# A change to a kernel

A Trainium2 kernel in raw Bass. Each change is traced through the code before it is run; then its result is given, and at the end why.

## The inputs

From the reference program:

~~~python
kernel_name = 'mk_xattn_ffn_d1_seqx_r4_5a819e'
~~~

The reference program's inputs, by name, type and shape:

~~~text
x: float32 [128, 128, 256]
ctx_1024: float32 [128, 128, 256]
L0_xattn_Wq: float32 [256, 256]
L0_xattn_bq: float32 [256]
L0_xattn_Wk: float32 [256, 256]
L0_xattn_bk: float32 [256]
L0_xattn_Wv: float32 [256, 256]
L0_xattn_bv: float32 [256]
L0_xattn_rel_emb: float32 [16, 249]
L0_ffn_gate_w: float32 [16, 256]
L0_ffn_Wg: float32 [16, 512, 256]
L0_ffn_Wu: float32 [16, 512, 256]
L0_ffn_Wd: float32 [16, 256, 512]
L0_ffn_Ws_g: float32 [512, 256]
L0_ffn_Ws_u: float32 [512, 256]
L0_ffn_Ws_d: float32 [256, 512]
~~~

## The kernel

This version passes the check below. Parts that the changes do not touch are left out, as marked.

~~~python
import concourse.bass as bass
from concourse import mybir
from contextlib import ExitStack
B, S, D = 128, 128, 256
H = 16
DK = D // H
E = 16
F = 512
CAP = S * 2 // E
P = 128
DC = D // P
FC = F // P
G = 4
GH = H // G
VW = DK + 1
# ... lines 16 to 18 left out
RELS = 2 * S - 1
# ... lines 20 to 24 left out
AX = mybir.AxisListType
def head_of(group, j):
    return (j // 2) * (H // 2) + 2 * group + j % 2
def wait(eng, sem, n):
    if not (isinstance(n, int) and n <= 0):
        eng.wait_ge(sem, n)
def count(eng, n):
    if not isinstance(n, int):
        eng.compute_val(n)
# ... lines 34 to 45 stand in the diff
    return not isinstance(b, int) or b < n
def attention_phase(nc, sem, x, ctx_in, wq, wk, wv, bq, bk, bv, rel, gate, x1_d, xn_d, lg_d):
    with ExitStack() as ctx:
        def sb(name, shape, dt=fp32):
            return ctx.enter_context(nc.sbuf_tensor(name, shape, dt))
        def pb(name, shape):
            return ctx.enter_context(nc.psum_tensor(name, shape, fp32))
        ident = sb("a_ident", [P, P])
        flip = sb("flip", [P, P])
        wq_s = sb("wq_s", [P, DC, D])
        wk_s = sb("wk_s", [P, DC, D])
        wv_s = sb("wv_s", [P, DC, D])
        gate_s = sb("gate_s", [P, DC, E])
        bq_s = sb("bq_s", [P, DC])
        bk_s = sb("bk_s", [P, DC])
        bv_row = sb("bv_row", [1, D])
        bv_all = sb("bv_all", [P, D])
        bias_in = sb("bias_in", [P, H, S])
        nbias = sb("nbias", [P, G, GH, S])
        parity = sb("parity", [P, 2])
        ppow = sb("ppow", [P, 1])
# ... lines 67 to 73 stand in the diff
        rs1 = [sb(f"rs1{s}", [P, 2]) for s in range(2)]
        xcT = [sb(f"xcT{s}", [P, 4, P]) for s in range(2)]
        qm = [sb(f"qm{s}", [P, DC, 2, P]) for s in range(2)]
        kT = [sb(f"kT{s}", [P, DC, P]) for s in range(2)]
        v1 = [sb(f"v1{s}", [P, H, VW]) for s in range(2)]
        sc = [sb(f"sc{s}", [P, G, GH, S]) for s in range(2)]
        nmax = [sb(f"nmax{s}", [P, G, GH]) for s in range(2)]
        pr = [sb(f"pr{s}", [P, G, GH, S]) for s in range(2)]
        pT = [sb(f"pT{s}", [P, G, GH, S]) for s in range(2)]
        rinv = [sb(f"rinv{s}", [P, H]) for s in range(2)]
        att = [sb(f"att{s}", [P, D]) for s in range(2)]
        x1 = [sb(f"x1{s}", [P, D]) for s in range(2)]
        st2 = [sb(f"st2{s}", [P, 6]) for s in range(2)]
        mv2 = [sb(f"mv2{s}", [P, 2]) for s in range(2)]
# ... lines 88 to 98 stand in the diff
        flip_made = sem("flip_made")
        flipped = sem("flipped")
        const_pool = sem("const_pool")
        const_dve = sem("const_dve")
        x_ld = [sem(f"x_ld{s}") for s in range(2)]
        c_ld = [sem(f"c_ld{s}") for s in range(2)]
        xb_done = sem("xb_done")
        stats1 = sem("stats1")
        var1 = sem("var1")
        eps1 = sem("eps1")
        rstd1 = sem("rstd1")
        xn_done = sem("xn_done")
        t_done = sem("t_done")
        xcT_done = sem("xcT_done")
        qk_done = sem("qk_done")
        v_done = sem("v_done")
        q_done = sem("q_done")
        kT_done = sem("kT_done")
        v1_done = sem("v1_done")
        s_done = sem("s_done")
        max_done = sem("max_done")
        exp_done = sem("exp_done")
        pt_done = sem("pt_done")
        pT_done = sem("pT_done")
        av_done = sem("av_done")
        rinv_done = sem("rinv_done")
        att_done = sem("att_done")
        x1_done = sem("x1_done")
# ... lines 127 to 130 left out
        x2_done = sem("x2_done")
        x2t_done = sem("x2t_done")
        x2T_done = sem("x2T_done")
        lgp_done = sem("lgp_done")
        lg_done = sem("lg_done")
        x1_st = [sem(f"x1_st{s}") for s in range(2)]
# ... lines 137 to 143 stand in the diff
            n_const = 0
            for dst, src in ((wq_s, wq), (wk_s, wk), (wv_s, wv)):
                sp.dma_start(dst[:, :, :], src.rearrange("(c p) n -> p c n", p=P)).then_inc(const_ld, 16)
            sp.dma_start(gate_s[:, :, :], gate.rearrange("(c p) n -> p c n", p=P)).then_inc(const_ld, 16)
            with nc.allow_non_contiguous_dma(reason="a bias vector is spread over the partitions once"):
                sp.dma_start(bq_s[:, :], bq.rearrange("(c p) -> p c", p=P)).then_inc(const_ld, 16)
                sp.dma_start(bk_s[:, :], bk.rearrange("(c p) -> p c", p=P)).then_inc(const_ld, 16)
            sp.dma_start(bv_row[:, :], bv.rearrange("(a n) -> a n", a=1)).then_inc(const_ld, 16)
            for h in range(H):
                win = bass.AP(rel.tensor, h * RELS, [[1, P], [1, S]])
                sp.dma_start(bias_in[:, h, :], win).then_inc(const_ld, 16)
# ... lines 155 to 196 stand in the diff
        @block.gpsimd
        def _(pool):
            pool.memset(ident[:, :], 0.0).then_inc(ident0, 1)
            pool.memset(flip[:, :], 0.0).then_inc(ident0, 1)
            pool.memset(parity[:, :], 0.0).then_inc(par0, 1)
            pool.memset(ppow[:, :], -0.5)
            pool.memset(epsc[:, :], EPS)
# ... lines 204 to 206 left out
            pool.affine_select(out=ident[:, :], in_=ident[:, :], compare_op=ALU.not_equal, fill=1.0,
                               base=0, pattern=[[-1, P]], channel_multiplier=1).then_inc(const_pool, 1)
            pool.wait_ge(const_ld, 16 * (7 + H))
# ... lines 210 to 249 stand in the diff
            pe.wait_ge(const_pool, 1)
            pe.wait_ge(flip_made, 1)
            for g in range(G):
                for j in range(GH):
                    last = pe.matmul(s_ps[g][:, j, :], flip[:, :], bias_in[:, head_of(g, j), :], start=True, stop=True)
# ... lines 255 to 311 stand in the diff
                if g == 0:
# ... lines 313 to 420 stand in the diff
                dve.memset(v1[s][:, :, DK:VW], 1.0).then_inc(const_dve, 1)
            dve.wait_ge(const_pool, 2)
            dve.wait_ge(par0, 1)
            blocks = ident[:, :].rearrange("p (a j d) -> p j a d", j=2, d=DK)
            for j in range(2):
                dve.tensor_reduce(parity[:, j:j + 1], blocks[:, j, :, :], AX.XY, ALU.add).then_inc(const_dve, 1)
            dve.wait_ge(const_dve, 4)
            dve.tensor_scalar(parity[:, :], parity[:, :], -float(DK) ** -0.5, None, ALU.mult).then_inc(const_dve, 1)
            dve.wait_ge(const_ld, 16 * (7 + H))
            dve.wait_ge(flipped, 1)
            for g in range(G):
                last = dve.tensor_copy(nbias[:, g, :, :], s_ps[g][:, :, :])
# ... lines 433 to 519 stand in the diff
        tot = sb("r_sum", [P, S])
        inv = sb("r_inv", [P, S])
        place = sb("r_place", [P, E, CAP], u32)
# ... lines 523 to 530 left out
        step = sem("r_step")
        exp_done = sem("r_exp_done")
# ... lines 533 to 536 left out
        def _(sp):
            sp.dma_start(raw[:, :, :], lg_d[:, :, :]).then_inc(lg_ld, 16)
        @block.gpsimd
        def _(pool):
            pool.memset(ident[:, :], 0.0).then_inc(zeroed, 1)
            pool.iota(first_row[:, :], pattern=[[0, 1]], base=0, channel_multiplier=S).then_inc(rows_made, 1)
            pool.wait_ge(zeroed, 1)
            pool.affine_select(out=ident[:, :], in_=ident[:, :], compare_op=ALU.not_equal, fill=1.0,
                               base=0, pattern=[[-1, P]], channel_multiplier=1).then_inc(ident_made, 1)
# ... lines 546 to 552 stand in the diff
            pe.wait_ge(places, 1)
            for half in range(HALF):
                last = pe.transpose(idx_ps[:, half, :], place_f[:, half * P:(half + 1) * P], ident[:, :])
# ... lines 556 to 575 stand in the diff
            dve.wait_ge(step, 5 + E)
            for e in range(E):
                dve.max_index(place[:, e, 0:8], wts[:, e, 0:8], score[:, e, :]).then_inc(step, 1)
            for e in range(E):
                dve.match_replace(rest[:, e, :], wts[:, e, 0:8], score[:, e, :], -1.0).then_inc(step, 1)
            dve.wait_ge(step, 5 + 3 * E)
            for e in range(E):
                dve.max(wts[:, e, 8:16], rest[:, e, :]).then_inc(step, 1)
            dve.wait_ge(step, 5 + 4 * E)
            for e in range(E):
                dve.max_index(place[:, e, 8:16], wts[:, e, 8:16], rest[:, e, :]).then_inc(step, 1)
            dve.wait_ge(rows_made, 1)
            dve.wait_ge(step, 5 + 5 * E)
# ... lines 589 to 591 left out
            dve.tensor_scalar(gidx[:, :], place_f[:, :], first_row_f[:, :], None, ALU.add)
            dve.wait_ge(turned, 1)
            dve.tensor_copy(idx_col[:, :, :], idx_ps[:, :, :])
def expert_phase(nc, sem, xn_rows, wg, wu, wd, gidx, wts, eo_d):
    Q = 4
    R = CAP // Q
    N = R * P
    with ExitStack() as ctx:
        def sb(name, shape, dt=fp32):
            return ctx.enter_context(nc.sbuf_tensor(name, shape, dt))
        def pb(name, shape):
            return ctx.enter_context(nc.psum_tensor(name, shape, fp32))
        ident = sb("e_ident", [P, P])
        raw = [sb(f"e_raw{k}", [P, DC * F]) for k in range(3)]
# ... lines 606 to 654 left out
        def rounds(n, s):
            return n // 2 + 1 if isinstance(n, int) else (n - s) // 2 + 1
# ... lines 657 to 665 left out
            def body(e, es, q):
                n = Q * e + q
                sp.wait_ge(ya_done, n + 1)
                sp.wait_ge(yb_done, n + 1)
                sp.dma_start(eo_d[:, e, q * R:(q + 1) * R, :], yo[q % 2][:, :, :]).then_inc(y_st[q % 2], 16)
                if q > 0 and below(e, E - 2):
                    load_weight(e + 2, q - 1)
# ... lines 673 to 676 left out
        def _(pool):
            pool.memset(ident[:, :], 0.0).then_inc(ident0, 1)
# ... lines 679 to 686 left out
            def gather(n, e, es, q):
                ready, used = count(pool, e + 1), count(pool, n - 1)
                pool.wait_ge(ident_made, 1)
                if q == 0:
                    pool.wait_ge(idx_done, ready)
                wait(pool, xt_done, used)
# ... lines 693 to 700 left out
            def body(e, es, q):
                n = Q * e + q
                if q == 1 and below(e, E - 1):
                    indices(e + 1, 1 - es)
                if q < Q - 2:
                    gather(n + 2, e, es, q + 2)
                elif below(e, E - 1):
                    gather(n + 2, e + 1, 1 - es, q + 2 - Q)
                for f in range(FC):
                    ready, used = count(pool, FC * n + f + 1), count(pool, n - 1)
                    pool.wait_ge(hhi_done, ready)
                    if f == 0:
                        wait(pool, y_done, used)
                    pool.tensor_tensor(hlo[q % 2][:, f, :], hid[f % 2][:, :], hhi[q % 2][:, f, :].bitcast(fp32),
                                       ALU.subtract).then_inc(hlo_done, 1)
# ... lines 716 to 753 left out
            def body(e, es, q):
                n = Q * e + q
                up(n, e, es, q, 0)
                if q > 0:
                    down(n - 1, es, q - 1)
                elif at_least(e, 1):
                    down(n - 1, 1 - es, Q - 1)
                up(n, e, es, q, 1)
                if below(e, E - 1) or q < Q - 1:
                    slots_T(n + 1, (q + 1) % Q)
                up(n, e, es, q, 2)
                up(n, e, es, q, 3)
# ... lines 766 to 768 left out
        def _(act):
# ... lines 770 to 773 left out
            def out_half(n, e, es, q):
# ... lines 775 to 778 left out
                for r in range(R // 2):
                    last = act.activation(yo[q % 2][:, r, :], y_ps[:, r, :], ACT.Copy,
                                          scale=w_e[es][:, q * R + r:q * R + r + 1])
# ... lines 782 to 792 left out
            def body(e, es, q):
                n = Q * e + q
                hidden(n, q, 0)
                hidden_hi(n, q, 0)
                if q > 0:
                    out_half(n - 1, e, es, q - 1)
                elif at_least(e, 1):
                    out_half(n - 1, e - 1, 1 - es, Q - 1)
                hidden(n, q, 1)
                hidden_hi(n, q, 1)
                if below(e, E - 1) or q < Q - 1:
                    slots_hi(n + 1, (q + 1) % Q)
                hidden(n, q, 2)
                hidden_hi(n, q, 2)
                hidden(n, q, 3)
                hidden_hi(n, q, 3)
# ... lines 809 to 844 left out
            def body(e, es, q):
                n = Q * e + q
                product(n, q, 0)
                if q > 0:
                    out_half(n - 1, e, es, q - 1)
                elif at_least(e, 1):
                    out_half(n - 1, e - 1, 1 - es, Q - 1)
                product(n, q, 1)
                if below(e, E - 1) or q < Q - 1:
                    slots_lo(n + 1, (q + 1) % Q)
                product(n, q, 2)
                product(n, q, 3)
                if below(e, E - 1):
                    if q == 0:
                        shares(e + 1, 1 - es)
                    else:
                        weight_parts(e + 1, 1 - es, q - 1)
            steps(dve, body)
            out_half(E * Q - 1, E - 1, 1, Q - 1)
def shared_phase(nc, sem, xn_d, x1_d, sg, su, sd, idx_col, eo_d, out):
    Q = 4
# ... lines 866 to 868 left out
    with ExitStack() as ctx:
        def sb(name, shape, dt=fp32):
            return ctx.enter_context(nc.sbuf_tensor(name, shape, dt))
        def pb(name, shape):
            return ctx.enter_context(nc.psum_tensor(name, shape, fp32))
        ident = sb("s_ident", [P, P])
        tok_i = sb("s_tok_i", [P, S], u32)
        tok = sb("s_tok", [P, S])
        raw = [sb(f"s_raw{k}", [P, DC * F]) for k in range(3)]
# ... lines 878 to 901 left out
        x_ld = [sem(f"s_x_ld{s}") for s in range(2)]
# ... lines 903 to 925 left out
        def rounds(n, s):
            return n // 2 + 1 if isinstance(n, int) else (n - s) // 2 + 1
        eo_v = eo_d.rearrange("b (h e) r d -> (e r) h b d", h=HALF)
        @block.sync
        def _(sp):
            def load(n, s):
                rows = bass.ds(n * Q, Q)
# ... lines 933 to 944 left out
            def body(n, s):
                sp.wait_ge(o_done, n + 1)
                sp.dma_start(out[bass.ds(n * Q, Q)].rearrange("b t d -> t b d"), yo[s][:, :, :]).then_inc(o_st[s], 16)
                if below(n, STEPS - 2):
                    load(n + 2, s)
# ... lines 950 to 953 left out
        def _(pool):
# ... lines 955 to 959 left out
            def body(n, s):
                for f in range(FC):
                    ready, used = count(pool, FC * n + f + 1), count(pool, n - 1)
                    pool.wait_ge(hhi_done, ready)
                    if f == 0:
                        wait(pool, y_done, used)
                    pool.tensor_tensor(hlo[s][:, f, :], hid[f % 2][:, :], hhi[s][:, f, :].bitcast(fp32),
                                       ALU.subtract).then_inc(hlo_done, 1)
            steps(pool, body)
        @block.tensor
        def _(pe):
            pe.wait_ge(ident_made, 1)
            def tokens_T(n, s):
                pe.wait_ge(x_ld[s], 16 * rounds(n, s))
# ... lines 974 to 991 left out
            def down(n, s):
                pe.wait_ge(hlo_done, FC * (n + 1))
                pe.wait_ge(eo_ld[s], 16 * HALF * rounds(n, s))
# ... lines 995 to 1008 left out
            def body(n, s):
                up(n, s, 0)
                if at_least(n, 1):
                    down(n - 1, 1 - s)
                up(n, s, 1)
                if below(n, STEPS - 1):
                    tokens_T(n + 1, 1 - s)
                up(n, s, 2)
                up(n, s, 3)
# ... lines 1018 to 1020 left out
        def _(act):
            def tokens_hi(n, s):
                act.wait_ge(xt_done, n + 1)
                wait(act, gu_done, FC * (n - 1))
                act.activation(xhi[s][:, :, :], x_ps[:, :, :], ACT.Copy).then_inc(xhi_done, 1)
# ... lines 1026 to 1029 left out
            def hidden_hi(n, s, f):
# ... lines 1031 to 1033 left out
                act.activation(hhi[s][:, f, :], hid[f % 2][:, :], ACT.Copy).then_inc(hhi_done, 1)
            tokens_hi(0, 0)
            def body(n, s):
                hidden(n, s, 0)
                hidden_hi(n, s, 0)
                hidden(n, s, 1)
                hidden_hi(n, s, 1)
                if below(n, STEPS - 1):
                    tokens_hi(n + 1, 1 - s)
                hidden(n, s, 2)
                hidden_hi(n, s, 2)
                hidden(n, s, 3)
                hidden_hi(n, s, 3)
            steps(act, body)
        @block.vector
        def _(dve):
            for k in range(3):
                dve.wait_ge(w_ld[k], 16)
                dve.tensor_copy(whi[k][:, :], raw[k][:, :]).then_inc(whi_done, 1)
                dve.wait_ge(whi_done, k + 1)
                dve.tensor_tensor(wlo[k][:, :], raw[k][:, :], whi[k][:, :].bitcast(fp32),
                                  ALU.subtract).then_inc(wlo_done, 1)
# ... lines 1056 to 1058 left out
            def tokens_lo(n, s):
                dve.wait_ge(xhi_done, n + 1)
                wait(dve, gu_done, FC * (n - 1))
                dve.tensor_tensor(xlo[s][:, :, :], x_ps[:, :, :], xhi[s][:, :, :].bitcast(fp32),
                                  ALU.subtract).then_inc(xlo_done, 1)
            def one_hot(n, s):
                wait(dve, y_done, n - 1)
                for half in range(HALF):
                    last = dve.tensor_tensor(
                        hot[s][:, half, :, :], tok[:, :].rearrange("p (o t) -> p o t", o=1).to_broadcast([P, Q, S]),
                        idx_col[:, half, bass.ds(n * Q, Q)].rearrange("p (b o) -> p b o", o=1)
                        .to_broadcast([P, Q, S]), ALU.is_equal)
                last.then_inc(hot_done, 1)
            def product(n, s, f):
                dve.wait_ge(gelu_done, FC * n + f + 1)
                wait(dve, hlo_done, FC * n + f - 1)
                dve.tensor_tensor(hid[f % 2][:, :], u_ps[f % 2][:, :], act_g[f % 2][:, :],
                                  ALU.mult).then_inc(hid_done, 1)
            def finish(n, s):
                dve.wait_ge(y_done, n + 1)
                dve.wait_ge(r_ld[s], 16 * rounds(n, s))
                if at_least(n, 2):
                    dve.wait_ge(o_st[s], 16 * (rounds(n, s) - 1))
                dve.tensor_tensor(yo[s][:, :, :], y_ps[:, :, :], res[s][:, :, :], ALU.add).then_inc(o_done, 1)
            tokens_lo(0, 0)
            def body(n, s):
                product(n, s, 0)
                if at_least(n, 1):
                    finish(n - 1, 1 - s)
                product(n, s, 1)
                if below(n, STEPS - 1):
                    tokens_lo(n + 1, 1 - s)
                product(n, s, 2)
                one_hot(n, s)
                product(n, s, 3)
            steps(dve, body)
            finish(STEPS - 1, 1)
# ... lines 1096 to 1102 stand in the diff
            return ctx.enter_context(nc.semaphore(name))
        attention_phase(nc, sem, x, ctx_in, wq, wk, wv, bq, bk, bv, rel, gate, x1_d, xn_d, lg_d)
        gidx = ctx.enter_context(nc.sbuf_tensor("gidx", [P, E * CAP], u32))
        wts = ctx.enter_context(nc.sbuf_tensor("wts", [P, E, CAP], fp32))
        idx_col = ctx.enter_context(nc.sbuf_tensor("idx_col", [P, E * CAP // P, B], fp32))
        routing_phase(nc, sem, lg_d, gidx, wts, idx_col)
        expert_phase(nc, sem, xn_d.rearrange("b t d -> (b t) d"), wg, wu, wd, gidx, wts, eo_d)
        shared_phase(nc, sem, xn_d, x1_d, sg, su, sd, idx_col, eo_d, out)
# ... lines 1111 to 1113 left out
def kernel(**inputs):
# ... lines 1115 to 1122 left out
    at = [j + n_rel if j < 0 else min(j, n_rel - 1) for j in range(MAXLEN - S, MAXLEN - S + RELS)]
    laid["L0_xattn_rel_emb"] = np.ascontiguousarray(rel[:, at[::-1]])
    nc = bacc.Bacc("TRN2", target_bir_lowering=False, num_devices=1)
    args = [nc.dram_tensor(f"in_{n}", laid[n].shape, mybir.dt.from_np(laid[n].dtype), kind="ExternalInput").ap()
            for n in _INS]
    out = nc.dram_tensor("out_0", (B, S, D), fp32, kind="ExternalOutput").ap()
# ... lines 1129 to 1131 left out
~~~

## The check

Each version is built for the chip and then run in the instruction-level simulator with its race detector on. The run must end, and the outputs must be finite and agree with the reference within bounds. A version can fail by a data race, a semaphore race, a deadlock, NaN or inf, wrong values, a read of memory that it has not written, or a refusal by the build. The simulator fills memory that was never written with NaN and refuses most reads of bytes that still belong to an earlier tile. The race detector takes semaphore waits and drains, with what follows from them, as order. Queue order serves between TensorE's matmuls and transposes, except in the row-tile case below; on another engine it does not order a compute instruction's write after an earlier compute instruction's read, whatever the distance. It also counts as data races, when nothing orders them, two engines on one PSUM bank and 32-partition quadrant, reads included; two matmuls from different row tiles of one tiling mode into one bank and quadrant; and two Pool instructions in which different Q7 cores both read or both write the same 16 partitions, the cores being counted from each operand's start partition. A wait on an engine's compute instruction covers its earlier compute instructions. Most reads of SBUF or PSUM bytes last written under another tensor's name are refused, padding included.

## Change 1, to the kernel above

~~~diff
--- before.py
+++ after.py
@@ -34,12 +34,12 @@
     return n
 def batches(eng, body):
     for b in range(4):
-        body(b, b % 2)
-    with eng.Fori(2, B // 2 - 1) as i:
-        for s in range(2):
-            body(2 * i + s, s)
-    for b in range(B - 2, B):
-        body(b, b % 2)
+        body(b, b)
+    with eng.Fori(1, B // 4 - 1) as i:
+        for s in range(4):
+            body(4 * i + s, s)
+    for b in range(B - 4, B):
+        body(b, b % 4)
 def at_least(b, n):
     return not isinstance(b, int) or b >= n
 def below(b, n):
@@ -67,7 +67,7 @@
         epsc = sb("epsc", [P, 1])
         xt = [sb(f"xt{s}", [P, D]) for s in range(2)]
         ct = [sb(f"ct{s}", [P, D]) for s in range(2)]
-        xb = [sb(f"xb{s}", [P, D]) for s in range(2)]
+        xb = [sb(f"xb{s}", [P, D]) for s in range(4)]
         xn = [sb(f"xn{s}", [P, D]) for s in range(2)]
         st1 = [sb(f"st1{s}", [P, 6]) for s in range(2)]
         mv1 = [sb(f"mv1{s}", [P, 2]) for s in range(2)]
@@ -88,11 +88,13 @@
         rs2 = [sb(f"rs2{s}", [P, 2]) for s in range(2)]
         x2 = [sb(f"x2{s}", [P, D]) for s in range(2)]
         x2T = [sb(f"x2T{s}", [P, DC, P]) for s in range(2)]
-        lg = [sb(f"lg{s}", [E, S]) for s in range(2)]
+        lg = [sb(f"lg{s}", [P, E]) for s in range(2)]
         s_ps = [pb(f"s_ps{g}", [P, GH, S]) for g in range(G)]
         front = pb("front", [P, 4, P])
-        ring = [pb("ringA", [P, 4, P]), pb("ringB", [P, 4, P])]
-        o_ps = pb("o_ps", [P, H, VW])
+        ring = [pb(f"ring{k}", [P, 4, P]) for k in range(2)]
+        o_ps = pb("o_ps", [P, H * VW + E])
+        o_heads = o_ps[:, 0:H * VW].rearrange("p (h d) -> p h d", d=VW)
+        o_logits = o_ps[:, H * VW:H * VW + E]
         const_ld = sem("const_ld")
         ident0 = sem("ident0")
         par0 = sem("par0")
@@ -137,7 +139,7 @@
         x2_st = [sem(f"x2_st{s}") for s in range(2)]
         lg_st = [sem(f"lg_st{s}") for s in range(2)]
         def rounds(b, s):
-            return b // 2 + 1 if isinstance(b, int) else (b - s) // 2 + 1
+            return b // 2 + 1 if isinstance(b, int) else (b - s % 2) // 2 + 1
         block = ctx.enter_context(nc.Block())
         @block.sync
         def _(sp):
@@ -155,42 +157,37 @@
             def load_x(b, s):
                 wait(sp, xn_done, b - 1)
                 wait(sp, xb_done, b - 1)
-                sp.dma_start(xt[s][:, :], x[b]).then_inc(x_ld[s], 16)
+                sp.dma_start(xt[s % 2][:, :], x[b]).then_inc(x_ld[s % 2], 16)
             def load_ctx(b, s):
                 wait(sp, t_done, b - 1)
-                sp.dma_start(ct[s][:, :], ctx_in[b]).then_inc(c_ld[s], 16)
-            load_x(0, 0)
-            load_ctx(0, 0)
-            load_x(1, 1)
-            load_ctx(1, 1)
-            load_x(2, 0)
+                sp.dma_start(ct[s % 2][:, :], ctx_in[b]).then_inc(c_ld[s % 2], 16)
+            for b in range(2):
+                load_x(b, b)
+                load_ctx(b, b)
+            load_x(2, 2)
+            load_ctx(2, 2)
+            load_x(3, 3)
             def store_rows(b, s):
                 sp.wait_ge(x1_done, b + 1)
-                sp.dma_start(x1_d[b], x1[s][:, :]).then_inc(x1_st[s], 16)
+                sp.dma_start(x1_d[b], x1[s % 2][:, :]).then_inc(x1_st[s % 2], 16)
                 sp.wait_ge(x2_done, b + 1)
-                sp.dma_start(xn_d[b], x2[s][:, :]).then_inc(x2_st[s], 16)
+                sp.dma_start(xn_d[b], x2[s % 2][:, :]).then_inc(x2_st[s % 2], 16)
             def store_logits(b, s):
                 sp.wait_ge(lg_done, b + 1)
-                sp.dma_start(lg_d[b], lg[s][:, :]).then_inc(lg_st[s], 16)
+                sp.dma_start(lg_d[b], lg[s % 2][:, :]).then_inc(lg_st[s % 2], 16)
             def body(b, s):
+                if below(b, B - 4):
+                    load_x(b + 4, s)
                 if below(b, B - 3):
-                    load_x(b + 3, 1 - s)
-                if below(b, B - 2):
-                    load_ctx(b + 2, s)
+                    load_ctx(b + 3, s + 3)
                 if at_least(b, 1):
-                    store_rows(b - 1, 1 - s)
-                if at_least(b, 2):
-                    store_logits(b - 2, s)
-            for b in range(4):
-                body(b, b % 2)
-            with sp.Fori(2, B // 2 - 2) as i:
-                for s in range(2):
-                    body(2 * i + s, s)
-            for b in range(B - 4, B):
-                body(b, b % 2)
-            store_rows(B - 1, 1)
-            store_logits(B - 2, 0)
-            store_logits(B - 1, 1)
+                    store_rows(b - 1, s - 1)
+                if at_least(b, 3):
+                    store_logits(b - 3, s - 3)
+            batches(sp, body)
+            store_rows(B - 1, 3)
+            for b in range(B - 3, B):
+                store_logits(b, b % 4)
             for s in range(2):
                 for done in (x1_st[s], x2_st[s], lg_st[s]):
                     sp.wait_ge(done, 16 * B // 2)
@@ -210,40 +207,42 @@
             pool.partition_broadcast(bv_all[:, :], bv_row[0:1, :], channels=P).then_inc(const_pool, 1)
             pool.wait_ge(const_pool, 2)
             def keep_residual(b, s):
-                pool.wait_ge(x_ld[s], 16 * rounds(b, s))
-                wait(pool, x1_done, b - 1)
-                pool.tensor_tensor(xb[s][:, :], xt[s][:, :], bv_all[:, :], ALU.add).then_inc(xb_done, 1)
+                pool.wait_ge(x_ld[s % 2], 16 * rounds(b, s))
+                wait(pool, x1_done, b - 3)
+                pool.tensor_tensor(xb[s % 4][:, :], xt[s % 2][:, :], bv_all[:, :], ALU.add).then_inc(xb_done, 1)
             def inverse_root(b, s, stats, mv, rs, eps, rstd):
                 pool.wait_ge(stats, b + 1)
-                pool.tensor_tensor(rs[s][:, 1:2], mv[s][:, 1:2], epsc[:, :], ALU.add).then_inc(eps, 1)
+                pool.tensor_tensor(rs[s % 2][:, 1:2], mv[s % 2][:, 1:2], epsc[:, :], ALU.add).then_inc(eps, 1)
                 pool.wait_ge(eps, b + 1)
-                pool.tensor_tensor(rs[s][:, 0:1], rs[s][:, 1:2], ppow[:, :], ALU.pow).then_inc(rstd, 1)
-            keep_residual(0, 0)
-            inverse_root(0, 0, stats1, mv1, rs1, eps1, rstd1)
-            keep_residual(1, 1)
-            inverse_root(1, 1, stats1, mv1, rs1, eps1, rstd1)
+                pool.tensor_tensor(rs[s % 2][:, 0:1], rs[s % 2][:, 1:2], ppow[:, :], ALU.pow).then_inc(rstd, 1)
+            for b in range(3):
+                keep_residual(b, b)
+                inverse_root(b, b, stats1, mv1, rs1, eps1, rstd1)
+            def residual(b, s):
+                pool.wait_ge(att_done, b + 1)
+                if at_least(b, 2):
+                    pool.wait_ge(x1_st[s % 2], 16 * (rounds(b, s) - 1))
+                pool.tensor_tensor(x1[s % 2][:, :], att[s % 2][:, :], xb[s % 4][:, :], ALU.add).then_inc(x1_done, 1)
             def second_norm(b, s):
                 inverse_root(b, s, stats2, mv2, rs2, eps2, rstd2)
                 ready, used, stored = count(pool, b + 1), count(pool, b - 1), count(pool, 16 * (rounds(b, s) - 1))
                 pool.wait_ge(const_pool, 2)
                 pool.wait_ge(rstd2, ready)
                 wait(pool, x2t_done, used)
-                wait(pool, x2_st[s], stored)
-                pool.tensor_scalar(x2[s][:, :], x1[s][:, :], mv2[s][:, 0:1], rs2[s][:, 0:1],
+                wait(pool, x2_st[s % 2], stored)
+                pool.tensor_scalar(x2[s % 2][:, :], x1[s % 2][:, :], mv2[s % 2][:, 0:1], rs2[s % 2][:, 0:1],
                                    ALU.subtract, ALU.mult).then_inc(x2_done, 1)
             def body(b, s):
                 if at_least(b, 1):
-                    second_norm(b - 1, 1 - s)
-                if below(b, B - 2):
-                    inverse_root(b + 2, s, stats1, mv1, rs1, eps1, rstd1)
-                pool.wait_ge(att_done, b + 1)
-                if at_least(b, 2):
-                    pool.wait_ge(x1_st[s], 16 * (rounds(b, s) - 1))
-                pool.tensor_tensor(x1[s][:, :], att[s][:, :], xb[s][:, :], ALU.add).then_inc(x1_done, 1)
-                if below(b, B - 2):
-                    keep_residual(b + 2, s)
+                    residual(b - 1, s - 1)
+                if below(b, B - 3):
+                    keep_residual(b + 3, s + 3)
+                    inverse_root(b + 3, s + 3, stats1, mv1, rs1, eps1, rstd1)
+                if at_least(b, 1):
+                    second_norm(b - 1, s - 1)
             batches(pool, body)
-            second_norm(B - 1, 1)
+            residual(B - 1, 3)
+            second_norm(B - 1, 3)
         @block.tensor
         def _(pe):
             pe.wait_ge(const_ld, 16 * (7 + H))
@@ -255,57 +254,52 @@
             last.then_inc(flipped, 1)
             def transposes(b, s):
                 pe.wait_ge(xn_done, b + 1)
-                pe.wait_ge(c_ld[s], 16 * rounds(b, s))
-                wait(pe, q_done, 4 * b)
-                wait(pe, kT_done, b)
+                pe.wait_ge(c_ld[s % 2], 16 * rounds(b, s))
+                wait(pe, v1_done, b - 1)
+                wait(pe, x2T_done, b - 4)
                 for c in range(DC):
-                    pe.transpose(front[:, c, :], xn[s][:, c * P:(c + 1) * P], ident[:, :])
+                    pe.transpose(front[:, c, :], xn[s % 2][:, c * P:(c + 1) * P], ident[:, :])
                 for c in range(DC):
-                    last = pe.transpose(front[:, DC + c, :], ct[s][:, c * P:(c + 1) * P], ident[:, :])
+                    last = pe.transpose(front[:, DC + c, :], ct[s % 2][:, c * P:(c + 1) * P], ident[:, :])
                 last.then_inc(t_done, 1)
             def project_qk(b, s):
                 pe.wait_ge(xcT_done, b + 1)
                 for w, o in ((wq_s, 0), (wk_s, DC)):
                     for m in range(DC):
                         for c in range(DC):
-                            last = pe.matmul(front[:, o + m, :], w[:, c, m * P:(m + 1) * P], xcT[s][:, o + c, :],
-                                             start=c == 0, stop=c == DC - 1)
+                            last = pe.matmul(front[:, o + m, :], w[:, c, m * P:(m + 1) * P],
+                                             xcT[s % 2][:, o + c, :], start=c == 0, stop=c == DC - 1)
                 last.then_inc(qk_done, 1)
             def project_v(b, s):
-                wait(pe, lg_done, b - 2)
-                wait(pe, pT_done, 4 * b - 5)
-                out = ring[1][:, 0:2, :].rearrange("p a n -> p (a n)")
+                pe.wait_ge(xcT_done, b + 1)
+                wait(pe, kT_done, b + 2 if below(b, B - 1) else B)
+                out = front[:, 0:DC, :].rearrange("p a n -> p (a n)")
                 for c in range(DC):
-                    last = pe.matmul(out, xcT[s][:, DC + c, :], wv_s[:, c, :], start=c == 0, stop=c == DC - 1)
+                    last = pe.matmul(out, xcT[s % 2][:, DC + c, :], wv_s[:, c, :], start=c == 0, stop=c == DC - 1)
                 last.then_inc(v_done, 1)
-            def scores(b, s):
-                if isinstance(b, int) and b == 0:
-                    pe.wait_ge(const_dve, 6)
-                wait(pe, max_done, H * b)
-                pe.wait_ge(q_done, 4 * (b + 1))
-                pe.wait_ge(kT_done, b + 1)
+            def rows_T(b, s):
+                pe.wait_ge(x2_done, b + 1)
+                for c in range(DC):
+                    last = pe.transpose(front[:, DC + c, :], x2[s % 2][:, c * P:(c + 1) * P], ident[:, :])
+                last.then_inc(x2t_done, 1)
+            def scores(b, s, pair):
+                wait(pe, max_done, H * (b - 1) + 2 * GH * (pair + 1))
+                if pair == 0:
+                    if isinstance(b, int) and b == 0:
+                        pe.wait_ge(const_dve, 6)
+                    pe.wait_ge(q_done, 4 * (b + 1))
+                    pe.wait_ge(kT_done, b + 1)
                 for j in range(GH):
-                    for g in range(G):
+                    for g in (2 * pair, 2 * pair + 1):
                         rows = slice(32 * g, 32 * g + 32)
-                        last = pe.matmul(s_ps[g][:, j, :], qm[s][rows, j // 2, j % 2, :], kT[s][rows, j // 2, :],
-                                         start=True, stop=True)
+                        last = pe.matmul(s_ps[g][:, j, :], qm[s % 2][rows, j // 2, j % 2, :],
+                                         kT[s % 2][rows, j // 2, :], start=True, stop=True)
                 last.then_inc(s_done, 1)
             def probs_T(b, s, g):
                 pe.wait_ge(exp_done, H * b + GH * (g + 1))
-                if g == 1:
-                    pe.wait_ge(pT_done, 4 * b + 1)
-                elif g == 2:
-                    if below(b, B - 1):
-                        pe.wait_ge(v1_done, b + 2)
-                    if at_least(b, 3):
-                        pe.wait_ge(x2T_done, b - 2)
-                elif g == 3:
-                    pe.wait_ge(pT_done, 4 * b + 2)
-                else:
-                    wait(pe, pT_done, 4 * b)
-                bank = ring[1] if g == 2 else ring[0]
+                wait(pe, pT_done, 4 * b + g - 1)
                 for j in range(GH):
-                    last = pe.transpose(bank[:, j, :], pr[s][:, g, j, :], ident[:, :])
+                    last = pe.transpose(ring[g % 2][:, j, :], pr[s % 2][:, g, j, :], ident[:, :])
                 last.then_inc(pt_done, 1)
             def weigh_values(b, s, g):
                 pe.wait_ge(pT_done, 4 * b + g + 1)
@@ -313,108 +307,113 @@
                     pe.wait_ge(v1_done, b + 1)
                     wait(pe, att_done, b)
                 for j in range(GH):
-                    last = pe.matmul(o_ps[:, head_of(g, j), :], pT[s][:, g, j, :], v1[s][:, head_of(g, j), :],
-                                     start=True, stop=True)
+                    last = pe.matmul(o_heads[:, head_of(g, j), :], pT[s % 2][:, g, j, :],
+                                     v1[s % 2][:, head_of(g, j), :], start=True, stop=True)
                 if g == G - 1:
                     last.then_inc(av_done, 1)
-            def rows_T(b, s):
-                pe.wait_ge(x2_done, b + 1)
-                pe.wait_ge(pT_done, 4 * b + 7 if not isinstance(b, int) or b < B - 1 else 4 * B)
-                for c in range(DC):
-                    last = pe.transpose(ring[1][:, c, :], x2[s][:, c * P:(c + 1) * P], ident[:, :])
-                last.then_inc(x2t_done, 1)
             def logits(b, s):
                 pe.wait_ge(x2T_done, b + 1)
                 for c in range(DC):
-                    last = pe.matmul(ring[1][0:E, 2, :], gate_s[:, c, :], x2T[s][:, c, :],
-                                     start=c == 0, stop=c == DC - 1)
+                    last = pe.matmul(o_logits, x2T[s % 2][:, c, :], gate_s[:, c, :], start=c == 0, stop=c == DC - 1)
                 last.then_inc(lgp_done, 1)
             transposes(0, 0)
             project_qk(0, 0)
-            project_v(0, 0)
-            scores(0, 0)
+            pe.wait_ge(kT_done, 1)
+            out = front[:, 0:DC, :].rearrange("p a n -> p (a n)")
+            for c in range(DC):
+                last = pe.matmul(out, xcT[0][:, DC + c, :], wv_s[:, c, :], start=c == 0, stop=c == DC - 1)
+            last.then_inc(v_done, 1)
+            scores(0, 0, 0)
+            scores(0, 0, 1)
+            pe.wait_ge(v1_done, 1)
+            transposes(1, 1)
+            project_qk(1, 1)
             def body(b, s):
+                if at_least(b, 1):
+                    weigh_values(b - 1, s - 1, G - 1)
+                if below(b, B - 2):
+                    pe.wait_ge(kT_done, b + 2)
+                    transposes(b + 2, s + 2)
                 if below(b, B - 1):
-                    transposes(b + 1, 1 - s)
-                if at_least(b, 2):
-                    logits(b - 2, s)
+                    scores(b + 1, s + 1, 0)
                 probs_T(b, s, 0)
-                if below(b, B - 1):
-                    project_qk(b + 1, 1 - s)
-                    project_v(b + 1, 1 - s)
+                if below(b, B - 2):
+                    project_qk(b + 2, s + 2)
                 probs_T(b, s, 1)
                 weigh_values(b, s, 0)
                 probs_T(b, s, 2)
                 weigh_values(b, s, 1)
+                if below(b, B - 1):
+                    project_v(b + 1, s + 1)
+                if at_least(b, 2):
+                    rows_T(b - 2, s - 2)
+                if below(b, B - 1):
+                    scores(b + 1, s + 1, 1)
                 probs_T(b, s, 3)
-                if below(b, B - 1):
-                    scores(b + 1, 1 - s)
                 weigh_values(b, s, 2)
-                weigh_values(b, s, 3)
-                if at_least(b, 1):
-                    rows_T(b - 1, 1 - s)
+                if at_least(b, 2):
+                    logits(b - 2, s - 2)
             batches(pe, body)
-            logits(B - 2, 0)
-            pe.wait_ge(lg_done, B - 1)
-            rows_T(B - 1, 1)
-            logits(B - 1, 1)
+            weigh_values(B - 1, 3, G - 1)
+            for b in range(B - 2, B):
+                pe.wait_ge(x2T_done, b)
+                rows_T(b, b % 4)
+                pe.wait_ge(att_done, B)
+                pe.wait_ge(lg_done, b)
+                logits(b, b % 4)
         @block.scalar
         def _(act):
             def front_T(b, s):
                 act.wait_ge(t_done, b + 1)
                 wait(act, v_done, b - 1)
-                act.activation(xcT[s][:, :, :], front[:, :, :], ACT.Copy).then_inc(xcT_done, 1)
+                act.activation(xcT[s % 2][:, :, :], front[:, :, :], ACT.Copy).then_inc(xcT_done, 1)
             def keys(b, s):
                 act.wait_ge(q_done, 4 * (b + 1))
-                wait(act, s_done, b - 1)
+                wait(act, s_done, 2 * (b - 1))
                 for c in range(DC):
-                    last = act.activation(kT[s][:, c, :], front[:, DC + c, :], ACT.Identity, bias=bk_s[:, c:c + 1])
+                    last = act.activation(kT[s % 2][:, c, :], front[:, DC + c, :], ACT.Identity,
+                                          bias=bk_s[:, c:c + 1])
                 last.then_inc(kT_done, 1)
             def values(b, s):
                 act.wait_ge(v_done, b + 1)
+                wait(act, x2t_done, b - 2)
                 wait(act, av_done, b - 1)
-                act.activation(v1[s][:, :, 0:DK],
-                               ring[1][:, 0:2, :].rearrange("p a (h d) -> p (a h) d", d=DK),
+                act.activation(v1[s % 2][:, :, 0:DK],
+                               front[:, 0:DC, :].rearrange("p a (h d) -> p (a h) d", d=DK),
                                ACT.Copy).then_inc(v1_done, 1)
+            def rows(b, s):
+                act.wait_ge(x2t_done, b + 1)
+                wait(act, lgp_done, b - 1)
+                act.activation(x2T[s % 2][:, :, :], front[:, DC:2 * DC, :], ACT.Copy).then_inc(x2T_done, 1)
             def exps(b, s, g):
                 wait(act, pt_done, 4 * (b - 2) + g + 1)
                 for j in range(GH):
                     act.wait_ge(max_done, H * b + GH * g + j + 1)
-                    act.activation(pr[s][:, g, j, :], sc[s][:, g, j, :], ACT.Exp,
-                                   bias=nmax[s][:, g, j:j + 1], scale=-1.0).then_inc(exp_done, 1)
-            def rows(b, s):
-                act.wait_ge(x2t_done, b + 1)
-                wait(act, lgp_done, b - 1)
-                act.activation(x2T[s][:, :, :], ring[1][:, 0:DC, :], ACT.Copy).then_inc(x2T_done, 1)
-            def logits(b, s):
-                act.wait_ge(lgp_done, b + 1)
-                if at_least(b, 2):
-                    act.wait_ge(lg_st[s], 16 * (rounds(b, s) - 1))
-                act.activation(lg[s][:, :], ring[1][0:E, 2, :], ACT.Copy).then_inc(lg_done, 1)
+                    act.activation(pr[s % 2][:, g, j, :], sc[s % 2][:, g, j, :], ACT.Exp,
+                                   bias=nmax[s % 2][:, g, j:j + 1], scale=-1.0).then_inc(exp_done, 1)
             front_T(0, 0)
             act.wait_ge(const_ld, 16 * (7 + H))
             keys(0, 0)
             act.wait_ge(const_dve, 3)
             values(0, 0)
+            front_T(1, 1)
+            keys(1, 1)
             def body(b, s):
-                if below(b, B - 1):
-                    front_T(b + 1, 1 - s)
-                if at_least(b, 2):
-                    logits(b - 2, s)
                 exps(b, s, 0)
-                if below(b, B - 1):
-                    keys(b + 1, 1 - s)
+                if below(b, B - 2):
+                    front_T(b + 2, s + 2)
                 exps(b, s, 1)
-                if below(b, B - 1):
-                    values(b + 1, 1 - s)
+                if below(b, B - 2):
+                    keys(b + 2, s + 2)
                 exps(b, s, 2)
                 exps(b, s, 3)
-                if at_least(b, 1):
-                    rows(b - 1, 1 - s)
+                if below(b, B - 1):
+                    values(b + 1, s + 1)
+                if at_least(b, 2):
+                    rows(b - 2, s - 2)
             batches(act, body)
-            logits(B - 2, 0)
-            rows(B - 1, 1)
-            logits(B - 1, 1)
+            rows(B - 2, 2)
+            rows(B - 1, 3)
         @block.vector
         def _(dve):
             for s in range(2):
@@ -433,87 +432,100 @@
             last.then_inc(const_dve, 1)
             dve.wait_ge(const_dve, 6)
             def stats(src, b, s, st, mv, var, done):
-                dve.bn_stats(st[s][:, :], src[s][:, :]).then_inc(var, 1)
+                dve.bn_stats(st[s % 2][:, :], src[s % 2][:, :]).then_inc(var, 1)
                 ready = count(dve, b + 1)
                 dve.wait_ge(const_dve, 6)
                 dve.wait_ge(var, ready)
-                dve.bn_aggr(mv[s][:, :], st[s][:, :]).then_inc(done, 1)
+                dve.bn_aggr(mv[s % 2][:, :], st[s % 2][:, :]).then_inc(done, 1)
             def stats_in(b, s):
-                dve.wait_ge(x_ld[s], 16 * rounds(b, s))
+                dve.wait_ge(x_ld[s % 2], 16 * rounds(b, s))
                 wait(dve, rstd1, b - 1)
                 stats(xt, b, s, st1, mv1, var1, stats1)
             def norm_in(b, s):
                 dve.wait_ge(rstd1, b + 1)
                 wait(dve, t_done, b - 1)
-                dve.tensor_scalar(xn[s][:, :], xt[s][:, :], mv1[s][:, 0:1], rs1[s][:, 0:1],
+                dve.tensor_scalar(xn[s % 2][:, :], xt[s % 2][:, :], mv1[s % 2][:, 0:1], rs1[s % 2][:, 0:1],
                                   ALU.subtract, ALU.mult).then_inc(xn_done, 1)
             def queries(b, s):
                 dve.wait_ge(qk_done, b + 1)
-                wait(dve, s_done, b - 1)
+                wait(dve, s_done, 2 * (b - 1))
                 for c in range(DC):
                     for j in range(2):
-                        dve.tensor_scalar(qm[s][:, c, j, :], front[:, c, :], bq_s[:, c:c + 1], parity[:, j:j + 1],
+                        dve.tensor_scalar(qm[s % 2][:, c, j, :], front[:, c, :], bq_s[:, c:c + 1], parity[:, j:j + 1],
                                           ALU.add, ALU.mult).then_inc(q_done, 1)
             def add_bias_and_max(b, s, g):
-                ready, used = count(dve, b + 1), count(dve, H * (b - 2) + GH * (g + 1))
+                ready, used = count(dve, 2 * b + g // 2 + 1), count(dve, H * (b - 2) + GH * (g + 1))
                 dve.wait_ge(const_dve, 6)
-                if g == 0:
-                    dve.wait_ge(s_done, ready)
+                dve.wait_ge(s_done, ready)
                 wait(dve, exp_done, used)
                 for j in range(GH):
-                    dve.tensor_tensor_reduce(out=sc[s][:, g, j, :], in0=s_ps[g][:, j, :], in1=nbias[:, g, j, :],
+                    dve.tensor_tensor_reduce(out=sc[s % 2][:, g, j, :], in0=s_ps[g][:, j, :], in1=nbias[:, g, j, :],
                                              scale=1.0, scalar=-LOWEST, op0=ALU.add, op1=ALU.min,
-                                             accum_out=nmax[s][:, g, j:j + 1]).then_inc(max_done, 1)
+                                             accum_out=nmax[s % 2][:, g, j:j + 1]).then_inc(max_done, 1)
             def probs_out(b, s, g):
                 dve.wait_ge(pt_done, 4 * b + g + 1)
                 if g == 0:
                     wait(dve, av_done, b - 1)
-                bank = ring[1] if g == 2 else ring[0]
-                dve.tensor_copy(pT[s][:, g, :, :], bank[:, :, :]).then_inc(pT_done, 1)
+                dve.tensor_copy(pT[s % 2][:, g, :, :], ring[g % 2][:, :, :]).then_inc(pT_done, 1)
             def normalise(b, s):
                 dve.wait_ge(av_done, b + 1)
                 wait(dve, x1_done, b - 1)
-                dve.reciprocal(rinv[s][:, :], o_ps[:, :, DK]).then_inc(rinv_done, 1)
+                dve.reciprocal(rinv[s % 2][:, :], o_heads[:, :, DK]).then_inc(rinv_done, 1)
+                if at_least(b, 2):
+                    logits_out(b - 2, s - 2)
                 dve.wait_ge(rinv_done, b + 1)
-                dve.tensor_tensor(att[s][:, :].rearrange("p (h d) -> p h d", d=DK), o_ps[:, :, 0:DK],
-                                  rinv[s][:, :].rearrange("p (h o) -> p h o", o=1).to_broadcast([P, H, DK]),
+                dve.tensor_tensor(att[s % 2][:, :].rearrange("p (h d) -> p h d", d=DK), o_heads[:, :, 0:DK],
+                                  rinv[s % 2][:, :].rearrange("p (h o) -> p h o", o=1).to_broadcast([P, H, DK]),
                                   ALU.mult).then_inc(att_done, 1)
+            def logits_out(b, s):
+                dve.wait_ge(lgp_done, b + 1)
+                if at_least(b, 2):
+                    dve.wait_ge(lg_st[s % 2], 16 * (rounds(b, s) - 1))
+                dve.tensor_copy(lg[s % 2][:, :], o_logits).then_inc(lg_done, 1)
             def stats_out(b, s):
                 dve.wait_ge(x1_done, b + 1)
                 wait(dve, x2_done, b - 1)
                 stats(x1, b, s, st2, mv2, var2, stats2)
-            for b in range(2):
+            for b in range(3):
                 stats_in(b, b)
                 norm_in(b, b)
-            queries(0, 0)
+                if b < 2:
+                    queries(b, b)
             def body(b, s):
                 add_bias_and_max(b, s, 0)
                 if at_least(b, 1):
-                    stats_out(b - 1, 1 - s)
+                    probs_out(b - 1, s - 1, 3)
                 add_bias_and_max(b, s, 1)
+                if at_least(b, 1):
+                    normalise(b - 1, s - 1)
                 add_bias_and_max(b, s, 2)
                 probs_out(b, s, 0)
                 add_bias_and_max(b, s, 3)
-                if below(b, B - 1):
-                    queries(b + 1, 1 - s)
+                if below(b, B - 2):
+                    queries(b + 2, s + 2)
+                if below(b, B - 3):
+                    stats_in(b + 3, s + 3)
                 probs_out(b, s, 1)
-                if below(b, B - 2):
-                    stats_in(b + 2, s)
+                if at_least(b, 1):
+                    stats_out(b - 1, s - 1)
                 probs_out(b, s, 2)
-                if below(b, B - 2):
-                    norm_in(b + 2, s)
-                probs_out(b, s, 3)
-                normalise(b, s)
+                if below(b, B - 3):
+                    norm_in(b + 3, s + 3)
             batches(dve, body)
-            stats_out(B - 1, 1)
+            probs_out(B - 1, 3, 3)
+            normalise(B - 1, 3)
+            stats_out(B - 1, 3)
+            logits_out(B - 2, 2)
+            logits_out(B - 1, 3)
 def routing_phase(nc, sem, lg_d, gidx, wts, idx_col):
     HALF = E * CAP // P
     with ExitStack() as ctx:
         def sb(name, shape, dt=fp32):
             return ctx.enter_context(nc.sbuf_tensor(name, shape, dt))
         ident = sb("r_ident", [P, P])
-        raw = sb("r_raw", [P, E, S])
-        ex = sb("r_exp", [P, E, S])
+        raw = sb("r_raw", [P, S, E])
+        less = sb("r_less", [P, S, E])
+        ex = sb("r_exp", [P, S, E])
         score = sb("r_score", [P, E, S])
         rest = sb("r_rest", [P, E, S])
         top = sb("r_max", [P, S])
@@ -546,7 +558,7 @@
         @block.scalar
         def _(act):
             act.wait_ge(step, 2)
-            act.activation(ex[:, :, :], rest[:, :, :], ACT.Exp).then_inc(exp_done, 1)
+            act.activation(ex[:, :, :], less[:, :, :], ACT.Exp).then_inc(exp_done, 1)
         @block.tensor
         def _(pe):
             pe.wait_ge(ident_made, 1)
@@ -556,20 +568,19 @@
             last.then_inc(turned, 1)
         @block.vector
         def _(dve):
-            def over_experts(t):
-                return t[:, :, :].rearrange("p e t -> p t e")
             def per_token(t):
-                return t[:, :].rearrange("p (o t) -> p o t", o=1).to_broadcast([P, E, S])
+                return t[:, :].rearrange("p (t o) -> p t o", o=1).to_broadcast([P, S, E])
             dve.wait_ge(lg_ld, 16)
-            dve.tensor_reduce(top[:, :], over_experts(raw), AX.X, ALU.max).then_inc(step, 1)
+            dve.tensor_reduce(top[:, :], raw[:, :, :], AX.X, ALU.max).then_inc(step, 1)
             dve.wait_ge(step, 1)
-            dve.tensor_tensor(rest[:, :, :], raw[:, :, :], per_token(top), ALU.subtract).then_inc(step, 1)
+            dve.tensor_tensor(less[:, :, :], raw[:, :, :], per_token(top), ALU.subtract).then_inc(step, 1)
             dve.wait_ge(exp_done, 1)
-            dve.tensor_reduce(tot[:, :], over_experts(ex), AX.X, ALU.add).then_inc(step, 1)
+            dve.tensor_reduce(tot[:, :], ex[:, :, :], AX.X, ALU.add).then_inc(step, 1)
             dve.wait_ge(step, 3)
             dve.reciprocal(inv[:, :], tot[:, :]).then_inc(step, 1)
             dve.wait_ge(step, 4)
-            dve.tensor_tensor(score[:, :, :], ex[:, :, :], per_token(inv), ALU.mult).then_inc(step, 1)
+            dve.tensor_tensor(score[:, :, :].rearrange("p e t -> p t e"), ex[:, :, :], per_token(inv),
+                              ALU.mult).then_inc(step, 1)
             dve.wait_ge(step, 5)
             for e in range(E):
                 dve.max(wts[:, e, 0:8], score[:, e, :]).then_inc(step, 1)
@@ -1096,7 +1107,7 @@
 def program(nc, x, ctx_in, wq, bq, wk, bk, wv, bv, rel, gate, wg, wu, wd, sg, su, sd, out):
     x1_d = nc.dram_tensor("x1_rows", [B, S, D], fp32).ap()
     xn_d = nc.dram_tensor("normed_rows", [B, S, D], fp32).ap()
-    lg_d = nc.dram_tensor("router_logits", [B, E, S], fp32).ap()
+    lg_d = nc.dram_tensor("router_logits", [B, S, E], fp32).ap()
     eo_d = nc.dram_tensor("expert_outputs", [B, E, CAP, D], fp32).ap()
     with ExitStack() as ctx:
         def sem(name):
~~~

### Trace

1. The hunks, in order.
- `batches`: four peeled trips, `Fori(1, B // 4 - 1)` with four steps, four peeled trips; `s` is now 0..3.
- SBUF: `xb` goes to 4 slots; `lg` becomes `[P, E]`.
- PSUM: `ring` is renamed; `o_ps` becomes `[P, H*VW + E]` with views `o_heads` and `o_logits`.
- `rounds`: uses `s % 2`.
- SP: loads go further ahead (x by 4, ctx by 3), logits are stored 3 late, and the private loop is gone.
- Pool: `residual` moves a batch later; `keep_residual` runs 3 ahead.
- PE: `transposes`/`project_qk` run 2 ahead; `project_v` and `rows_T` move into `front`; scores split into pairs; logits go to `o_logits`.
- ACT: reordered; the logits copy moves to DVE.
- DVE: reordered, with `logits_out` and `s_done` counted in twos.
- Routing: `[P, S, E]` layout and a new `less`; `lg_d` is `[B, S, E]`.

2. Loop bounds. The old `Fori(2, B // 2 - 1)` with a tail from 126 shows an exclusive end. New: i = 1..30, b = 4..123, tail 124..127. All 128 appear. `load_x(b + 4)` reaches 127 at b = 123; with prologue 0..3 that is 128 loads. ctx: prologue 0..2, then b+3 for b ≤ 124. Negative `s` is safe: -1 % 2 = 1, -1 % 4 = 3. `rounds(4i-1, -1)` = (4i-2)//2+1 = 2i, and at i = 1 this is 2 = 3//2+1. `logits_out(b-3)` at b = 4 waits for 16*(1-1) = 0, harmless.

3. Space and operands. PSUM: 4 `s_ps` + `front` + 2 `ring` + `o_ps` at 288*4 = 1152 B, within one bank and allocated last: eight banks. SBUF grows by about 2 KiB here, and 8 KiB in routing. Logits matmul: stationary `x2T` [128,128], moving `gate_s[:, c, :]` [128,16], output [128,16], matching `lg` and `lg_d[b]`. Legal.

4. Does any engine meet PE in the `front` bank? PE's body(b) sequence is `transposes(b+2)`, `project_qk(b+2)`, `project_v(b+1)`, `rows_T(b-2)`.
- `transposes(b+2)` follows `kT_done` b+2 (`keys(b+1)`, itself after `q_done`), `v1_done` b+1 (`values(b)`) and `x2T_done` b-2 (`rows(b-3)`). All earlier readers are finished.
- `project_qk(b+2)` waits `xcT_done` b+3.
- `project_v(b+1)` waits `kT_done` b+3, so queries and keys of b+2 are over.
- `rows_T(b-2)` follows immediately, while ACT might read V in the same bank. `values(b+1)` has `wait(act, x2t_done, b - 2)`, i.e. b-1, exactly the increment of `rows_T(b-2)`. At b = 2: `values(3)` needs 1, from `rows_T(0)`. At b = 0, 1 no `rows_T` exists. Closed.
- DVE against ACT: keys wait for `q_done`; `queries(b+2)` waits `qk_done` b+3, behind all earlier ACT reads.

5. The tail of `front`. At b = 126 `transposes` is skipped, and its waits go with it. `project_v(127)` waits only `kT_done` 128, which `keys(127)` meets in ACT body 125 before `values(126)` and `rows(123)`. Can they collide? Before it PE runs `probs_T(126, 0)`, waiting `exp_done` 16*126+4, from ACT body 126, after both reads; a wait on an engine's compute instruction covers its earlier compute instructions. Body 127's `rows_T(125)` is likewise behind exps of 127. In the epilogue `pe.wait_ge(x2T_done, b)` covers `rows(125)` and then `rows(126)`. Ordered.

6. `o_ps`, shared by PE and DVE. `weigh_values(b, 0)` waits `att_done` b, the end of `normalise(b-1)`, which holds `logits_out(b-3)`. `logits(b-2)` comes later in that PE body, so it overwrites nothing being read. DVE returns only at `av_done` b+1, incremented in PE body b+1 after `logits(b-2)`. PE's next write waits `att_done` b+1. Bits: the Trainium skill's PSUM page says a first matmul clears the bank's bits, not its data; the two logits matmuls are adjacent, and every head is a single start-and-stop matmul, so no open group is cut. Epilogue: `att_done` B, then `lg_done` 126 and 127 order the two logits around `logits_out(125)` and `logits_out(126)`.

7. `ring`. `probs_T(b, g)` waits 4b+g-1: at g = 0, 4b-1 is `probs_out(b-1, 2)`, same bank; g = 1 gives 4b, `(b-1, 3)`; g = 3 gives 4b+2, `(b, 1)`. Right. `pT[s]` is rewritten at g = 0 after `av_done` b-1, which covers `weigh_values(b-2, ...)`.

8. Scores. Pair p of b+1 waits `max_done` 16b+8(p+1), the reads of its own two banks for b. DVE waits `s_done` 2b+g//2+1. `qm` and `kT` for b+2 wait 2(b+1), both pairs of b. At b = 0 the counts are -8 and 0, skipped. Each bank g keeps row tile 32g.

9. The rotating SBUF buffers.
- `xcT[b%2]`: `front_T(b+2)` waits `v_done` b+1, after `project_v(b)`.
- `v1[(b+1)%2]`: `av_done` b.
- `xb`: `keep_residual(b+3)` overwrites slot (b-1)%4 after `x1_done` b, from `residual(b-1)`. Is `xb` complete at `residual`, on the same queue? Each `keep_residual` is followed by `inverse_root`, whose `eps` wait on a later Pool instruction covers it.
- `x1[b%2]` over `second_norm(b-2)`'s read: `second_norm(b-1)`'s `eps2` wait, issued between, covers it. `stats_out(b-2)` precedes `att_done` b+1.
- `xt`: `load_x(b+4)` waits `xn_done` and `xb_done` b+3.
- `mv1`, `rs1`: `bn_aggr` waits `var`, covering the older `norm_in` on DVE, and Pool waits `stats1`.
- `mv2`, `st2`, `rs2`: `stats_out(b-1)` waits `x2_done` b-2.
- `lg`: `lg_st` with rounds-1; `x2T`: `lgp_done` b-1.

10. Is there a cycle? Prologue: PE does batch 0, then `transposes(1)`; DVE's `queries(1)` waits `qk_done` 2, while PE needs only `const_dve` 6, `q_done` 4 and `kT_done` 1 for scores(0). ACT does keys(0), values(0), then `front_T(1)`. SP's `load_ctx(2)` waits `t_done` 1, independent of `load_x(3)`. All advance.
Middle trip b: DVE `add 0`, `probs_out(b-1, 3)`, `add 1`; PE's first step needs pT 4b and its scores need 16b+8, both already issued. Pool's `residual(b-1)` follows `normalise(b-1)`; `stats_in(b+3)` precedes `stats_out(b-1)` on DVE, matching Pool's `inverse_root(b+3)` before `second_norm(b-1)`. PE's `rows_T(b-2)` needs `x2_done` b-1, from Pool body b-1. ACT's `values(b+1)` precedes `rows(b-2)`, which PE's `logits(b-2)` awaits. No back edge.
End: `logits_out(127)` needs the store of 125, which SP issues after `x2_done` 128; that needs `stats_out(127)`, earlier on DVE, and `x2t_done` 126. No cycle.

11. Routing. `raw`, `less` and `ex` are `[P, S, E]`; the X reduction now runs over experts and gives `[P, S]`. `less` is written at step 2, before ACT's `wait_ge(step, 2)`. `score` is written through a transposed view and holds the same `[P, E, S]` data. `rest` is now first written by `match_replace`, before its reads at step 5+3E. Values are unchanged.

12. Weighing. No fault was found. The riskiest access is `rows_T` beside `values` in `front`; `wait(act, x2t_done, b - 2)` closes it, and the skipped waits at b = 126 are replaced by `exp_done`. What remains is the builder's handling of four-step index expressions, which the printed lines do not decide. The forecast is a pass.

Verdict before the run: it passes the check (chance of passing: 88 in 100).

### Result

The version passed the check.

## Why change 1 passed

A near version failed with a data race:

~~~text
PsumBankConflict: PSUM bank conflict (core 0): Activation READ(front) and the earlier PE WRITE(front) both use PSUM bank 4, partitions 0-31, and nothing orders them: the earlier instruction is PE instruction #226 and engine Activation is only synchronized with PE instructions through #224.
Prior Instruction I-887 :  PE Matmult out=[dt.float32@front_set+384:[[512, 128], [1, 128]]] in=[dt.float32@a_ident_set:[[128, 128], [1, 128]], dt.float32@x20_set+128:[[256, 128], [1, 128]]] start_tensor_calc=True stop_tensor_calc=True is_transpose=True tile_size=(128, 128) tile_position=(0, 0)  update:S[x2t_done]++1
[cut]
~~~

From that version to this one:

~~~diff
--- before.py
+++ after.py
@@ -377,4 +377,5 @@
             def values(b, s):
                 act.wait_ge(v_done, b + 1)
+                wait(act, x2t_done, b - 2)
                 wait(act, av_done, b - 1)
                 act.activation(v1[s % 2][:, :, 0:DK],
~~~

`rows_T` and `project_v` now both write `front`, and ACT reads V out of the same bank. In PE's `body`, `rows_T(b - 2, s - 2)` directly follows `project_v(b + 1, s + 1)`, and between them PE waits only `x2_done`, which says nothing about ACT's `values(b + 1)`. ACT's `values` waits `v_done`, which covers PE only as far as the V matmuls.

The added `wait(act, x2t_done, b - 2)` holds the read back. For `values(b + 1)` the count is b-1, exactly what `rows_T(b - 2)` raises.

The near version lacks only this line. Its message names PE #226, a transpose into `front+384`, which is block 3 or `DC + 1`, from slot `x20`, with update `x2t_done`. That is `rows_T`, likely batch 0. ACT was synchronised only through #224, likely the V matmul that raises `v_done`, two transposes earlier. The reader is then likely `values(3)`.

The rule comes from the check and the PSUM page of the Trainium skill: two engines on one bank and quadrant collide even at different columns. V lies in blocks 0 and 1, the transposes in 2 and 3.

The trace in hindsight. The forecast was right, and step 4 decided it: it picked out `rows_T` beside `values` and closed it with the line whose absence made the near version race. Step 12 names the same pair as the riskiest. One number is false. Step 3, "SBUF grows by about 2 KiB here": two more `xb` slots add 2048 B, but `lg` shrinks from 512 to 64 B in each of two slots, so the net is 1152 B. Step 5's "waits only `kT_done` 128" leaves out `project_v`'s wait for `xcT_done` 128; its conclusion stands. The result settles step 12's doubt about "four-step index expressions" for build and simulator; behaviour on a chip is not run.

To carry over. When a change moves another matmul output into a PSUM bank and quadrant that a second engine reads, check that the reader waits for the last PE write there issued before PE's next wait that covers the read, directly or through another engine, not only for the write that made its own data.
